# A change to a kernel

A Trainium2 kernel in raw Bass. Each change is traced through the code before it is run; then its result is given, and at the end why.

## The inputs

The reference program's inputs, by name, type and shape:

~~~text
x: float32 [128, 64, 128]
ctx_1024: float32 [128, 64, 128]
L0_attn_Wq: float32 [128, 1024]
L0_attn_bq: float32 [1024]
L0_attn_Wk: float32 [128, 1024]
L0_attn_bk: float32 [1024]
L0_attn_Wv: float32 [128, 1024]
L0_attn_bv: float32 [1024]
L0_attn_Wproj: float32 [1024, 128]
L0_attn_bproj: float32 [128]
L0_attn_wq_feat: float32 [64, 32]
L0_attn_wk_feat: float32 [64, 32]
L0_xattn_Wq: float32 [128, 128]
L0_xattn_bq: float32 [128]
L0_xattn_Wk: float32 [128, 128]
L0_xattn_bk: float32 [128]
L0_xattn_Wv: float32 [128, 128]
L0_xattn_bv: float32 [128]
L0_xattn_Wo: float32 [128, 128]
L0_xattn_bo: float32 [128]
L0_ffn_W_fc: float32 [512, 128]
L0_ffn_ln_w: float32 [512]
L0_ffn_ln_b: float32 [512]
L0_ffn_W_proj: float32 [128, 512]
~~~

## The kernel

This version passes the check below. Parts that the changes do not touch are left out, as marked.

~~~python
import numpy as np
import concourse.bass as bass
from concourse import mybir
from contextlib import ExitStack
NB = 128
T = 64
D = 128
NG = 16
H = 16
SMALL1 = (0, 64, 128, 136, 144, 176)
SMALL2 = (0, 128, 132, 260, 388, 516, 644, 772, 773, 774, 778, 781, 785, 913)
class Passed:
    def __init__(self, e):
        self.e, self.value = e, {}
    def wait_ge(self, sem, value):
        if self.value.get(sem.name, 0) < value:
# ... lines 17 to 23 stand in the diff
q3@0 gam biasA g4+@0 g5@0 split@1 xb@0 loadc@0 g6@0 g7@0 c0+@0 dT@0 c1+@0 loadx@1 loadx@2 c2+@0 c3@0 xw c4@0 c5+@0 c6@0 c7+@0 bias2 bc0@0 csplit@0
bias3 sbar
"""
PERIOD = """
k0 k1 down0@4 down1@4 k2 score0@2 split@-1 loadc score1@2 o0@1 o1@1 rows@2 st1@1 g0+ g1+ g2+ g3 ap2@3 down2@4 k3 down3@4 ab2@3 q0 prob0@2 prob1@2 st3@4
ap1@1 ap3@4 c0+ c1 pv0@2 x1s@1 ab1@1 ks gs0@3 c2 gs1@3 pv1@2 stat@3 up0@3 up1@3 up2@3 up3@3 q1 gh0@3 oturn0@2 cs0@2 kst q2 cs1@2 oturn1@2 q3 g4 g5 g6
# ... lines 30 to 44 stand in the diff
    on_act, word = word.endswith("+"), word.rstrip("+")
    name = word if word in WHOLE else word.rstrip("0123456789")
    return name, int(word[len(name):] or 0), int(lag or 0), on_act
def plan():
    at = []
    for name, t, n, on_act in map(step, HEAD.split()):
        at.append((name, n, t, on_act))
    for n in range(1, NG - 1):
        for name, t, lag, on_act in map(step, PERIOD.split()):
            if 0 <= n - lag < NG:
                at.append((name, n - lag, t, on_act))
    for name, t, n, on_act in map(step, TAIL.split()):
        at.append((name, NG - n, t, on_act))
    return at
def decoder_kernel(nc, a, out):
# ... lines 60 to 62 left out
    two = range(2)
    with ExitStack() as ctx:
        def sb(name, cols, dt=F32, parts=128):
            return ctx.enter_context(nc.sbuf_tensor(name, [parts, cols], dt))
        def sem(name):
            return ctx.enter_context(nc.semaphore("s_" + name))
# ... lines 69 to 74 stand in the diff
        uses = {}
        for name, s, t, _ in PLAN:
            for i in range(WIDE.get(name, 1) if name in BANKED else 0):
                uses[name, s, WIDE.get(name, 1) * t + i] = (len(uses) % 8, len(uses) // 8 + 1)
        def filled(name, s, t=0):
            b, n = uses[name, s, t]
            return full[b], n
        def emptied(name, s, t=0):
            b, n = uses[name, s, t]
            return empty[b], n
        Qm, Kg, PT, kp = [sb(f"Qm{i}", 2048) for i in two], sb("Kg", 2048), [sb(f"PT{i}", 2048) for i in two], sb("kp", 2048)
        gall, yo = sb("gall", 2048), [sb(f"yo{i}", 512) for i in two]
        g = [gall[:, 512 * t:512 * t + 512] for t in range(4)]
        xs, xT, cxT = [sb(f"xs{i}", 512) for i in two], sb("xT", 512), sb("cxT", 512)
# ... lines 89 to 94 left out
        ident, lnw, xWq, xWk, xWv, xWo, xbv, xbq, xbk, jm, bm, hm, pick = [small2[:, SMALL2[i]:SMALL2[i + 1]] for i in range(13)]
# ... lines 96 to 100 left out
        nbeta, biasA, bias2, bias3 = sb("nbeta", 128), sb("biasA", 128), sb("bias2", 128), sb("bias3", 128)
        tfc, tpj, pick16, bqm, bkm = sb("tfc", 512, F16), sb("tpj", 512, F16), sb("pick16", 128, F16), sb("bqm", 4), sb("bkm", 4)
# ... lines 103 to 105 left out
        qT, xb = sb("qT", 2048), sb("xb", 512)
# ... lines 107 to 110 left out
        x1s, x1h = sb("x1s", 1024, F16), x1T[:, :].bitcast(F16)
        xWh, xWl = sb("xWh", 512, F16), sb("xWl", 512, F16)
        xWqh, xWkh, xWvh, xWoh = [xWh[:, 128 * i:128 * i + 128] for i in range(4)]
        xWql, xWkl, xWvl, xWol = [xWl[:, 128 * i:128 * i + 128] for i in range(4)]
        cxs = sb("cxs", 1024, F16)
        Km, Vblk = [sb(f"Km{i}", 512) for i in two], [sb(f"Vblk{i}", 2048) for i in two]
        Qu, OT = sb("Qu", 512), [sb(f"OT{i}", 512) for i in two]
        mx, Mrow, M2 = [sb(f"mx{i}", 64) for i in two], [sb(f"Mrow{i}", 128, F16, 64) for i in two], [sb(f"M2{i}", 1024, F16) for i in two]
        rs, cn, cT = [sb(f"rs{i}", 32) for i in two], [sb(f"cn{i}", 256) for i in two], [sb(f"cT{i}", 512, F16) for i in two]
        cs = [sb(f"cs{i}", 512, F16) for i in two]
        x2 = [sb(f"x2{i}", 512) for i in two]
        x2s, x2T = sb("x2s", 1024, F16), sb("x2T", 1024, F16)
# ... lines 123 to 129 stand in the diff
        s_xT, s_sel = sem("xT_loaded"), sem("sel")
        s_xs, s_cx = [sem(f"xs{i}_loaded") for i in two], sem("cxT_loaded")
        s_mrow = [sem(f"M{i}_spread") for i in two]
        s_y = [sem(f"y{i}_stored") for i in two]
        s_const, s_zero = sem("constants"), sem("zeros")
        s_hi = {k: sem(k + "_hi") for k in ("wq", "wk")}
        s_rows, s_prep = sem("prep_rows"), sem("prep_ternary")
        s_xh, s_xl = sem("xh"), sem("xl")
        s_De, s_Dv, s_Dblk, s_xb = sem("D_eps"), sem("Dv"), sem("Dblk"), sem("xb")
        s_x1b, s_x2b = sem("x1_biased"), sem("x2_biased")
        s_qm, s_rs = sem("Q_masked"), sem("rs")
        s_nr, s_ms, s_x2c = sem("mean_rstd"), sem("mean_part"), sem("x2_less_mean")
        s_ch, s_cl, s_cT = sem("c_hi"), sem("c_lo"), [sem(f"c{t}_transposed") for t in two]
        s_xwh, s_xwl = sem("xW_hi"), sem("xW_lo")
# ... lines 144 to 150 stand in the diff
        ZEROS = 6
        K4 = KSz[:, 0:1024].rearrange("p (b g c) -> p b g c", b=8, g=4)
        Kown = [KSz[:, 256 * t:256 * t + 288].rearrange("p (b g c) -> p g b c", b=2, g=4)[:, :, :, 0:4] for t in range(4)]
        qG = qT[:, :].rearrange("p (g t n) -> p t g n", g=4, t=4)
        def tile(t, w=128):
            return slice(t * w, t * w + w)
        def pe_program(e):
            w = Passed(e)
            def start(name, s, t=0):
                b, n = uses[name, s, t]
                if n > 1:
                    w.wait_ge(empty[b], n - 1)
                return bank[b], full[b]
# ... lines 164 to 178 left out
            def mh(c2):
# ... lines 180 to 186 left out
                        m = e.matmul(bank[uses["mh", 0, c][0]][:, tile(k)], WvT[r, tile(i)], Wpj[r, tile(i)], start=True, stop=True)
# ... lines 188 to 208 left out
            def gam():
# ... lines 210 to 212 left out
            def sbar():
# ... lines 214 to 218 left out
            def kexp(s, t):
# ... lines 220 to 225 left out
            def qexp(s, g_):
# ... lines 227 to 268 left out
            def gmat(s, b):
# ... lines 270 to 274 left out
            def cmat(s, b):
# ... lines 276 to 284 left out
            def outp(s, half):
# ... lines 286 to 304 left out
            def flip(s):
# ... lines 306 to 310 left out
            def kproj(s):
                bk, done = start("kproj", s)
                w.wait_ge(s_xwl, 1)
# ... lines 314 to 317 left out
            def qproj(s):
                bk, done = start("qproj", s)
                if s in flipped:
                    w.wait_ge(*emptied("flip", s))
                    e.matmul(bk[:, :], xWq[:, :], x1T[:, :], start=True, stop=True).then_inc(done, 1)
                else:
                    w.wait_ge(s_xwl, 1)
# ... lines 325 to 328 left out
            def vproj(s):
                bk, done = start("vproj", s)
                w.wait_ge(s_xwl, 1)
# ... lines 332 to 335 left out
                    m = e.matmul(bk[:, tile(t)], cxs[:, tile(4 + t)], xWvh[:, :], start=False, stop=True)
                m.then_inc(done, 1)
            def score(s, tp):
# ... lines 339 to 345 stand in the diff
                        bk, done = start("score", s, 4 * tp + j)
                        rows = slice(32 * j, 32 * j + 32)
                        for bb in two:
                            b, k = 4 * tp + 2 * bb + t2, 4 * tp + 2 * t2 + bb
                            m = e.matmul(bk[64 * bb:64 * bb + 64, tile(t2, 256)], Qu[rows, tile(b, 64)],
                                         Kg[rows, :].rearrange(by_head, g=4)[:, :, tile(k, 64)], start=True, stop=True)
                        if t2 == 1:
                            m.then_inc(done, 1)
            def rows(s):
                bk, done = start("rows", s)
                for i in range(8):
                    w.wait_ge(*emptied("score", s, i))
                e.transpose(bk[0:64, 0:128], mx[s % 2][:, :], ident[:, :]).then_inc(done, 1)
            def prob(s, tp):
                p = s % 2
# ... lines 361 to 366 stand in the diff
                    for bb in two:
                        e.matmul(bk[64 * bb:64 * bb + 64, :], pick16[32 * j:32 * j + 2, tile(bb, 64)], M2[p][32 * j:32 * j + 2, tile(tp, 512)], start=True, stop=False)
                for t2 in two:
                    for j in range(4):
                        bk, done = start("prob", s, 4 * tp + j)
                        rows = slice(32 * j, 32 * j + 32)
# ... lines 373 to 378 left out
            def pv(s, tp):
                bk, done = start("pv", s, tp)
                w.wait_ge(s_zero, ZEROS)
                w.wait_ge(*emptied("vproj", s))
                for j in range(4):
                    w.wait_ge(*emptied("prob", s, 4 * tp + j))
                for t2 in two:
                    for hh in range(H):
                        g_, j = hh // 4, hh % 4
                        c0 = 512 * j + 256 * t2 + 64 * g_
                        m = e.matmul(bk[32 * j:32 * j + 32, tile(2 * g_ + t2, 64)], V3[s % 2][:, 32 * tp + 16 * t2 + hh, :], PT[tp][:, c0:c0 + 64],
                                     start=True, stop=True)
                m.then_inc(done, 1)
            def oturn(s, tp):
                bk, done = start("oturn", s, tp)
                w.wait_ge(*emptied("pv", s, tp))
# ... lines 395 to 408 stand in the diff
                for t in range(4):
                    w.wait_ge(s_ln["2"], 4 * s + t + 1)
                    m = e.transpose(bk[:, tile(t)], x2[s % 2][:, tile(t)], ident[:, :])
                m.then_inc(done, 1)
# ... lines 413 to 440 stand in the diff
                    fold("wq", WqT, fq, s_WqT)
                elif name == "wk":
                    fold("wk", WkT, fk, s_WkT)
                elif name == "wb":
                    fold_bias()
                elif name == "mh":
# ... lines 447 to 453 left out
                elif name == "gam":
                    gam()
                elif name == "bias3":
                    acc("bias3", lnb, tpr, None, 4)
                elif name == "sbar":
                    sbar()
                elif name in ("ks", "kst", "dT", "bc", "flip", "kproj", "qproj", "vproj", "rows", "flip3"):
# ... lines 461 to 467 stand in the diff
                bk = bank[uses[name, s, t][0]][0:parts, 0:cols]
                w.wait_ge(*filled(name, s, t))
                src = bk if shape is None else bk.rearrange(shape, k=4)
                e.activation(dst, src, ACT.Copy, scale=scale).then_inc(emptied(name, s, t)[0], 1)
            def hi(name, dst):
                w.wait_ge(*filled(name, 0))
                e.activation(dst[:, :], bank[uses[name, 0, 0][0]][:, :], ACT.Copy).then_inc(s_hi[name], 1)
            def mh(c2):
# ... lines 476 to 478 left out
            def nbeta_():
                w.wait_ge(*filled("nbeta", 0))
                e.activation(nb, bank[uses["nbeta", 0, 0][0]][:, 0:128], ACT.Copy)
                copy("nbeta", 0, 0, nbeta[:, :], cols=128, scale=-1e-6)
            def kexp(s, t):
# ... lines 484 to 486 left out
                e.activation(kp[:, tile(t, 512)], bank[uses["k", s, t][0]][:, :], ACT.Exp).then_inc(emptied("k", s, t)[0], 1)
            def qexp(s, g_):
                w.wait_ge(*filled("q", s, g_))
                w.wait_ge(*emptied("wb", 0))
                if s > 0:
                    w.wait_ge(*filled("o", s - 1, 3))
                e.activation(qT[:, tile(g_, 512)], bank[uses["q", s, g_][0]][:, :], ACT.Exp, bias=qb[:, g_:g_ + 1]).then_inc(emptied("q", s, g_)[0], 1)
            def ksum(s):
                if s > 0:
                    w.wait_ge(*filled("kst", s - 1))
                copy("ks", s, 0, KS[:, :])
            def gmat(s, b):
# ... lines 499 to 503 left out
            def cmat(s, b):
# ... lines 505 to 507 left out
            def xw():
                w.wait_ge(s_small2, 16)
                e.activation(xWh[:, :], xWall, ACT.Copy).then_inc(s_xwh, 1)
            def x1hi(s):
                w.wait_ge(s_ln["1"], 4 * s + 4)
                if s > 0:
                    w.wait_ge(s_x1T, 16 * s)
                e.activation(x1s[:, 0:512], x1[s % 2][:, :], ACT.Copy).then_inc(s_x1h, 1)
            def flip(s):
                if s > 0:
                    w.wait_ge(*filled("qproj", s - 1))
                copy("flip", s, 0, x1T[:, :])
            def kproj(s):
                w.wait_ge(s_const, 5)
                if s > 1:
                    w.wait_ge(*filled("prob", s - 2, 7))
                w.wait_ge(*filled("kproj", s))
                bk = bank[uses["kproj", s, 0][0]]
                e.activation(Km[s % 2][:, :], bk[:, :], ACT.Identity, bias=xbk[:, 0:1])
                if s > 0:
                    w.wait_ge(*filled("score", s - 1, 7))
                for g_ in range(4):
                    m = e.activation(Kg[:, tile(g_, 512)], bk[:, :], ACT.Identity, scale=hm[:, g_:g_ + 1], bias=bkm[:, g_:g_ + 1])
                m.then_inc(emptied("kproj", s)[0], 1)
            def qproj(s):
                p = s % 2
                w.wait_ge(s_const, 4)
                if s > 1:
                    w.wait_ge(*filled("prob", s - 2, 7))
# ... lines 537 to 543 stand in the diff
            def vproj(s):
                p = s % 2
                w.wait_ge(s_zero, ZEROS)
                if s > 1:
                    w.wait_ge(*filled("pv", s - 2, 1))
                w.wait_ge(*filled("vproj", s))
                b3 = bank[uses["vproj", s, 0][0]][:, :].rearrange("p (n c) -> p n c", c=8)
                e.activation(V3[p][0:64, :, 0:8], b3[0:64], ACT.Copy)
                e.activation(V3[p][64:128, :, 9:17], b3[64:128], ACT.Copy).then_inc(emptied("vproj", s)[0], 1)
            def rows(s):
# ... lines 554 to 556 left out
            def prob(s, tp):
                w.wait_ge(*filled("prob", s, 4 * tp))
                if s > 0:
                    w.wait_ge(*filled("pv", s - 1, tp))
                else:
                    w.wait_ge(*emptied("biasA", 0))
                    w.wait_ge(*emptied("bias2", 0))
                    w.wait_ge(*emptied("nbeta", 0))
                for j in range(4):
                    i = 4 * tp + j
                    w.wait_ge(*filled("prob", s, i))
                    e.activation(PT[tp][:, tile(j, 512)], bank[uses["prob", s, i][0]][:, :], ACT.Exp, scale=SM).then_inc(emptied("prob", s, i)[0], 1)
            def pv(s, tp):
                if s > 0:
                    w.wait_ge(*filled("oturn", s - 1, tp))
                copy("pv", s, tp, OT[tp][:, :])
            def chi(s, tp):
                w.wait_ge(*emptied("oturn", s, tp))
                if s > 0:
                    w.wait_ge(s_cT[tp], 16 * s)
                e.activation(cs[tp][:, 0:256], cn[tp][:, :], ACT.Copy).then_inc(s_ch, 1)
            def flip3(s):
# ... lines 579 to 601 stand in the diff
                    w.wait_ge(s_gT[t - 2], 16 * (s + 1))
                elif s > 0:
                    w.wait_ge(s_gT[t + 2], 16 * s)
                e.activation(gs[t % 2][:, 0:512], g[t][:, :], ACT.Copy).then_inc(s_gh, 1)
            for name, s, t, on_act in PLAN:
                if name == "wq":
# ... lines 608 to 618 left out
                elif name in ("biasA", "bias2", "bias3"):
                    copy(name, 0, 0, {"biasA": biasA, "bias2": bias2, "bias3": bias3}[name][:, :], cols=128)
                elif name == "sbar":
                    for k in ("wq", "wk", "wb"):
                        w.wait_ge(*emptied(k, 0))
                    copy("sbar", 0, 0, Sneg, cols=128, scale=-1.0)
                elif name == "nbeta":
# ... lines 626 to 637 stand in the diff
                e.memset(ones[:, :], 1.0).then_inc(s_const, 1)
                e.memset(mhalf[:, :], -0.5).then_inc(s_const, 1)
                e.memset(KSz[:, :], 0.0).then_inc(s_const, 1)
            def lo(name, dst):
                w.wait_ge(s_hi[name], 1)
                e.tensor_tensor(dst[1][:, :], bank[uses[name, 0, 0][0]][:, :], dst[0][:, :], ALU.subtract).then_inc(emptied(name, 0)[0], 1)
            def xw():
                w.wait_ge(s_xwh, 1)
                w.wait_ge(s_small2, 16)
                e.tensor_tensor(xWl[:, :], xWall, xWh[:, :], ALU.subtract).then_inc(s_xwl, 1)
            def sel_():
                w.wait_ge(s_const, 1)
                w.wait_ge(s_small2, 16)
                e.tensor_scalar(sel, ones[:, :], bm[:, 2:3], None, ALU.mult).then_inc(s_sel, 1)
            def bias_cols():
                w.wait_ge(*filled("wb", 0))
                e.tensor_copy(qb[:, :], bank[uses["wb", 0, 0][0]][:, 0:4]).then_inc(emptied("wb", 0)[0], 1)
            def gam():
# ... lines 656 to 660 left out
                w.wait_ge(*filled("gam", 0))
                e.tensor_scalar(hg[:, 0:2], bk[:, 0:2], 1.0 / 65536, 1e-6, ALU.mult, ALU.add).then_inc(emptied("gam", 0)[0], 1)
                w.wait_ge(*emptied("gam", 0))
                e.tensor_scalar(hg[:, 2:4], hg[:, 0:2], -0.5, None, ALU.mult).then_inc(s_prep, 1)
                w.wait_ge(s_prep, 1)
                e.tensor_scalar(hg[:, 0:2], hg[:, 0:2], 0.5, None, ALU.mult).then_inc(s_rows, 1)
# ... lines 667 to 683 left out
                e.tensor_copy(KS[:, :], bank[uses["ks", s, 0][0]][:, :]).then_inc(emptied("ks", s)[0], 1)
            def flip(s):
# ... lines 686 to 688 left out
                e.tensor_copy(x1T[:, :], bank[uses["flip", s, 0][0]][:, :]).then_inc(emptied("flip", s)[0], 1)
            def pv(s, tp):
# ... lines 691 to 693 left out
                e.tensor_copy(OT[tp][:, :], bank[uses["pv", s, tp][0]][:, :]).then_inc(emptied("pv", s, tp)[0], 1)
# ... lines 695 to 706 left out
            def denom(s):
# ... lines 708 to 710 left out
                e.tensor_scalar(De[:, :], bank[uses["dT", s, 0][0]][:, 0:64], 1e-6, None, ALU.add).then_inc(emptied("dT", s)[0], 1)
                w.wait_ge(*emptied("dT", s))
# ... lines 713 to 715 left out
            def broadcast(s):
                for g_ in range(4):
                    w.wait_ge(*emptied("q", s, g_))
                for t in range(4):
                    w.wait_ge(*filled("bc", s, t))
                    e.tensor_tensor(qG[:, t], qG[:, t], bank[uses["bc", s, t][0]][:, :].rearrange("p (g n) -> p g n", g=4),
                                    ALU.mult).then_inc(emptied("bc", s, t)[0], 1)
            def gmat(s, b):
# ... lines 724 to 728 left out
                e.tensor_copy(GT[b % 4][:, :], bank[uses["g", s, b][0]][:, :]).then_inc(emptied("g", s, b)[0], 1)
            def cmat(s, b):
# ... lines 731 to 733 left out
                e.tensor_copy(Cb[b][:, :], bank[uses["c", s, b][0]][:, :]).then_inc(emptied("c", s, b)[0], 1)
            def outp(s, half):
                p = s % 2
                w.wait_ge(s_xb, s + 1)
                if s > 1:
                    w.wait_ge(*emptied("proj", s - 2, 1))
                for t in (2 * half, 2 * half + 1):
                    w.wait_ge(*filled("o", s, t))
# ... lines 742 to 747 stand in the diff
                if s > 0:
                    w.wait_ge(s_rstd[k], s)
                if s > 0 and k == "4":
                    w.wait_ge(s_nr, s)
                for t in range(4):
                    e.bn_aggr(mv[k][:, 2 * t:2 * t + 2], st[k][:, 6 * t:6 * t + 6]).then_inc(s_mv[k], 1)
                w.wait_ge(s_mv[k], 4 * s + 4)
            def apply(k, s, x):
                w.wait_ge(s_rstd[k], s + 1)
                for t in range(4):
                    e.tensor_scalar(x[:, tile(t)], x[:, tile(t)], mv[k][:, 2 * t:2 * t + 1], rstd[k][:, t:t + 1], ALU.subtract, ALU.mult).then_inc(s_ln[k], 1)
            def qproj(s):
# ... lines 760 to 764 left out
                m.then_inc(emptied("qproj", s)[0], 1)
            def score(s, tp):
                if s > 1:
                    w.wait_ge(*filled("rows", s - 2))
                for j in range(4):
                    i = 4 * tp + j
                    c0 = 16 * j + 8 * tp
                    w.wait_ge(*filled("score", s, i))
                    e.tensor_reduce(mx[s % 2][:, c0:c0 + 8], bank[uses["score", s, i][0]][:, :].rearrange("p (n k) -> p n k", k=64), AX.X, ALU.max).then_inc(emptied("score", s, i)[0], 1)
            def oturn(s, tp):
                n = 2 * s + tp + 1
                b3 = bank[uses["oturn", s, tp][0]][:, :].rearrange("p (m c) -> p m c", c=32)
                to = cn[tp][:, :].rearrange("p (b m c) -> p m b c", b=2, m=16)
                r3 = rs[tp][:, :].rearrange("p (m b) -> p m b", b=2)
                w.wait_ge(*filled("oturn", s, tp))
                e.reciprocal(r3, b3[:, :, 8:18:9]).then_inc(s_rs, 1)
# ... lines 781 to 784 left out
                e.tensor_tensor(to, own, r3.unsqueeze(3).to_broadcast([128, 16, 2, 8]), ALU.mult).then_inc(emptied("oturn", s, tp)[0], 1)
            def proj(s, tp):
                p = s % 2
                w.wait_ge(s_x1b, s + 1)
                if s > 1:
                    w.wait_ge(*emptied("down", s - 2, 3))
                w.wait_ge(*filled("proj", s, tp))
                e.tensor_tensor(x2[p][:, tile(tp, 256)], bank[uses["proj", s, tp][0]][:, 0:256], x1[s % 2][:, tile(tp, 256)], ALU.add).then_inc(emptied("proj", s, tp)[0], 1)
# ... lines 793 to 808 stand in the diff
                w.wait_ge(s_x2c, s + 1)
                if s > 1:
                    w.wait_ge(s_y[p], 16 * (s // 2))
# ... lines 812 to 817 stand in the diff
                    lo("wq", Wqf)
                elif name == "wk":
                    lo("wk", Wkf)
                elif name == "wb":
                    bias_cols()
                elif name == "gam":
                    gam()
                elif name == "xw":
                    xw()
                elif name == "nbeta":
# ... lines 828 to 835 stand in the diff
                    x, ready = {"st1": (x1, "o"), "st2": (x2, "proj"), "st3": (yo, "down")}[name]
                    stats(name[2], s, [x[s % 2][:, tile(i)] for i in range(4)], ready)
                elif name in ("ap1", "ap2", "ap3"):
                    apply(name[2], s, {"ap1": x1, "ap2": x2, "ap3": yo}[name][s % 2])
                elif name == "flip3":
                    flip3(s)
                elif name == "stat":
# ... lines 843 to 850 stand in the diff
                for i in two:
                    n = 3 * i
                    w.wait_ge(s_zero, n)
                    e.memset(Vblk[i][:, :], 0.0).then_inc(s_zero, 1)
# ... lines 855 to 859 left out
            def split(s):
                p = s % 2
                w.wait_ge(s_xT, 16 * (s + 1))
                if s > 1:
                    w.wait_ge(*filled("q", s - 2, 3))
                e.tensor_copy(xh[p][:, :], xT[:, :]).then_inc(s_xh, 1)
                w.wait_ge(s_xh, s + 1)
                e.tensor_tensor(xl[p][:, :], xT[:, :], xh[p][:, :], ALU.subtract).then_inc(s_xl, 1)
            def csplit(s):
                w.wait_ge(s_cx, 16 * (s + 1))
                if s > 0:
                    w.wait_ge(*filled("kproj", s - 1))
                    w.wait_ge(*filled("vproj", s - 1))
                e.tensor_copy(cxs[:, 0:512], cxT[:, :]).then_inc(s_cxh, 1)
                w.wait_ge(s_cxh, s + 1)
                e.tensor_tensor(cxs[:, 512:1024], cxT[:, :], cxs[:, 0:512], ALU.subtract).then_inc(s_cxl, 1)
# ... lines 876 to 884 left out
            def denom(s):
# ... lines 886 to 889 left out
                e.tensor_tensor(Dblk[:, :].rearrange("p (b n) -> p b n", b=2), Dv[:, :].unsqueeze(1).to_broadcast([128, 2, 64]),
                                bm[:, 0:2].unsqueeze(2).to_broadcast([128, 2, 64]), ALU.mult).then_inc(s_Dblk, 1)
            def root(k, s):
                w.wait_ge(s_mv[k], 4 * s + 4)
                e.tensor_scalar(ve[k][:, :], mv[k][:, 1::2], 1e-5, 1.0, ALU.add, ALU.mult).then_inc(s_ve[k], 1)
# ... lines 895 to 897 left out
            def st(k, s):
                if s > 0:
                    w.wait_ge(s_ln[k], 4 * s)
                root(k, s)
            def x1lo(s):
                w.wait_ge(s_ln["1"], 4 * s + 4)
                w.wait_ge(s_x1h, s + 1)
                e.tensor_tensor(x1s[:, 512:1024], x1[s % 2][:, :], x1s[:, 0:512], ALU.subtract).then_inc(s_x1l, 1)
            def ab1(s):
                w.wait_ge(s_ln["1"], 4 * s + 4)
                w.wait_ge(*emptied("bias2", 0))
                if s in flipped:
                    w.wait_ge(*filled("flip", s))
                else:
                    w.wait_ge(s_x1l, s + 1)
                addbias(x1[s % 2], x1[s % 2], bias2).then_inc(s_x1b, 1)
            def ap2(s):
                x = x2[s % 2]
                w.wait_ge(s_ln["2"], 4 * s + 4)
                if s > 0:
                    w.wait_ge(s_x2T, 16 * s)
                e.tensor_copy(x2s[:, 0:512], x[:, :]).then_inc(s_x2h, 1)
                w.wait_ge(s_x2h, s + 1)
                e.tensor_tensor(x2s[:, 512:1024], x[:, :], x2s[:, 0:512], ALU.subtract).then_inc(s_x2l, 1)
            def ab2(s):
                if s in by_pe:
                    w.wait_ge(*filled("flip3", s))
                    w.wait_ge(s_ln["2"], 4 * s + 4)
                else:
                    w.wait_ge(s_x2l, s + 1)
                w.wait_ge(*emptied("bias3", 0))
                addbias(x2[s % 2], x2[s % 2], bias3).then_inc(s_x2b, 1)
            def gscale(s, t):
                w.wait_ge(s_Wff, 32)
                w.wait_ge(s_st["4"], 4 * s + t + 1)
                e.tensor_tensor(g[t][:, :], g[t][:, :], lnr[:, :], ALU.mult).then_inc(s_gs, 1)
            def glo(s, t):
                w.wait_ge(s_gh, 4 * s + t + 1)
                w.wait_ge(s_gs, 4 * s + t + 1)
                e.tensor_tensor(gs[t % 2][:, 512:1024], g[t][:, :], gs[t % 2][:, 0:512], ALU.subtract).then_inc(s_gl, 1)
            def stat(s):
                if s > 0:
                    w.wait_ge(*emptied("down", s - 1, 3))
                root("4", s)
                w.wait_ge(s_rstd["4"], s + 1)
                e.tensor_tensor(nr[:, :], mv["4"][:, 0::2], rstd["4"][:, :], ALU.mult).then_inc(s_nr, 1)
                w.wait_ge(s_nr, s + 1)
                w.wait_ge(*emptied("sbar", 0))
                w.wait_ge(s_x2b, s + 1)
                w.wait_ge(s_x2T, 16 * min(s + 1, NG - len(by_pe)))
                e.tensor_tensor(ms.rearrange("p (t d) -> p t d", t=4), Sneg.unsqueeze(1).to_broadcast([128, 4, 128]),
# ... lines 949 to 954 stand in the diff
                e.tensor_tensor(cs[tp][:, 256:512], cn[tp][:, :], cs[tp][:, 0:256], ALU.subtract).then_inc(s_cl, 1)
            for name, s, t, on_act in PLAN:
                if name == "zeros":
# ... lines 958 to 963 stand in the diff
                    {"gs": gscale, "gl": glo, "cs": clo}[name](s, t)
        def sp_program(e):
            w = Passed(e)
# ... lines 967 to 984 left out
            def loadx(s):
                p = s % 2
                if s > 0:
                    w.wait_ge(s_xl, s)
                e.dma_start(xT[:, :], a["xT"][s]).then_inc(s_xT, 16)
# ... lines 990 to 993 left out
            def loadc(s):
# ... lines 995 to 997 left out
            def rows(s):
                p = s % 2
                if s > 1:
                    w.wait_ge(*filled("prob", s - 2, 7))
                w.wait_ge(*emptied("rows", s))
                for bb in two:
                    e.dma_start(M2[p][bb:128:32, :].rearrange("p (m n) -> p m n", n=64), Mrow[p][:, tile(bb, 64)]).then_inc(s_mrow[p], 16)
            def x1turn(s):
                w.wait_ge(s_x1l, s + 1)
                if s > 0:
                    w.wait_ge(*filled("qproj", s - 1))
                e.dma_start(x1h[:, :].rearrange("p (n c) -> p n c", n=8), x1s[:, :], transpose=True).then_inc(s_x1T, 16)
            def ap2(s):
                w.wait_ge(s_x2l, s + 1)
                if s > 0:
                    w.wait_ge(*filled("up", s - 1, 3))
                e.dma_start(x2T[:, :].rearrange("p (n c) -> p n c", n=8), x2s[:, :], transpose=True).then_inc(s_x2T, 16)
            def glo(s, t):
                w.wait_ge(s_gl, 4 * s + t + 1)
                if s > 0:
                    w.wait_ge(*filled("down", s - 1, t))
                e.dma_start(gT[t][:, :].rearrange("p (n c) -> p n c", n=8), gs[t % 2][:, :], transpose=True).then_inc(s_gT[t], 16)
            def cturn(s, tp):
                w.wait_ge(s_cl, 2 * s + tp + 1)
                if s > 0:
                    w.wait_ge(*filled("proj", s - 1, tp))
# ... lines 1024 to 1031 stand in the diff
                elif name in ("loadx", "loadc", "rows", "ap3") or name == "ap2" and s not in by_pe:
                    {"loadx": loadx, "loadc": loadc, "rows": rows, "ap2": ap2, "ap3": ap3}[name](s)
                elif name == "x1s":
                    x1turn(s)
                elif name == "gl":
                    glo(s, t)
# ... lines 1038 to 1044 stand in the diff
            sp_program(e)
        @block.gpsimd
        def _(e):
            pool_program(e)
        @block.scalar
        def _(e):
            act_program(e)
        @block.vector
        def _(e):
            dve_program(e)
        @block.tensor
        def _(e):
# ... lines 1057 to 1069 left out
def kernel(**inputs):
# ... lines 1071 to 1097 left out
    xb = [w[f"L0_xattn_b{k}"].reshape(4, 4, 8).transpose(1, 2, 0).reshape(128, 1) for k in "qk"]
# ... lines 1099 to 1117 left out
~~~

## The check

Each version is built for the chip and then run in the instruction-level simulator with its race detector on. The run must end, and the outputs must be finite and agree with the reference within bounds. A version can fail by a data race, a semaphore race, a deadlock, NaN or inf, wrong values, a read of memory that it has not written, or a refusal by the build. The simulator fills memory that was never written with NaN and refuses most reads of bytes that still belong to an earlier tile.

## Change 1, to the kernel above

~~~diff
--- before.py
+++ after.py
@@ -17,7 +17,7 @@
             self.e.wait_ge(sem, value)
             self.value[sem.name] = value
 WIDE = {"score": 4, "prob": 4, "mh": 2, "bc": 4, "o": 2}
-BANKED = "k q ks kst dT bc g c o flip kproj vproj qproj score rows prob pv oturn proj flip3 up turn down wq wk wb mh biasA bias2 nbeta gam bias3 sbar".split()
+BANKED = "k q ks kst dT bc g c o flip kproj vproj qproj score rows prob pv oturn cturn proj flip3 up turn down wq wk wb mh biasA bias2 nbeta gam bias3 sbar".split()
 WHOLE = "small1 small2 x1s flip3 ab1 ab2 st1 st2 st3 ap1 ap2 ap3 bias2 bias3".split()
 HEAD = """
 wb wk wq k0@0 small1 k1@0 zeros WkT k2@0 WqT split@0 k3@0 q0@0 q1@0 ks@0 g0+@0 g1+@0 loadx@0 mh0 mh1 Wvp g2+@0 g3+@0 bv q2@0 small2 kst@0 Wff nbeta
@@ -30,15 +30,15 @@
 gs2@3 gl0@3 g7 gh1@3 qproj@1 gl1@3 kproj@1 c3 dT c4+ c5 c6 gs3@3 c7+ proj0@2 csplit proj1@2 vproj@1 xb gh2@3 st2@2 gl2@3 loadx@-2 gl3@3 gh3@3 bc0
 """
 TAIL = """
-k0@1 k1@1 score0@3 ap2@4 k2@1 ab2@4 kproj@2 xb@1 score1@3 o0@2 o1@2 st1@2 rows@3 g0+@1 gs0@4 g1@1 down0@5 down1@5 down2@5 up0@4 up1@4 ap1@2 down3@5 up2@4
-up3@4 x1s@2 k3@1 stat@4 g2@1 g3@1 prob0@3 c0@1 gh0@4 gs1@4 c1@1 loadc@1 prob1@3 c2@1 qproj@2 ks+@1 gl0@4 pv0+@3 gs2@4 gh1@4 gs3@4 gl1@4 pv1+@3 q0@1
-cs0@3 kst@1 oturn0@3 q1@1 cs1@3 oturn1@3 gl2@4 ab1@2 csplit@1 gh2@4 down0@4 score0@2 gl3@4 score1@2 gh3@4 c3+@1 vproj@2 proj0@3 q2@1 q3@1 proj1@3
+k0@1 k1@1 score0@3 ap2@4 k2@1 ab2@4 kproj@2 xb@1 score1@3 o0@2 o1@2 st1@2 rows@3 g0+@1 gs0@4 g1@1 down0@5 down1@5 down2@5 up0@4 up1@4 ap1@2 down3@5
+up2@4 up3@4 x1s@2 k3@1 stat@4 g2@1 g3@1 prob0@3 c0@1 gh0@4 gs1@4 c1@1 loadc@1 prob1@3 c2@1 qproj@2 ks+@1 gl0@4 pv0+@3 gs2@4 gh1@4 gs3@4 gl1@4 pv1+@3
+q0@1 cs0@3 kst@1 oturn0@3 q1@1 cs1@3 oturn1@3 gl2@4 ab1@2 csplit@1 gh2@4 down0@4 score0@2 gl3@4 score1@2 gh3@4 c3+@1 vproj@2 proj0@3 q2@1 q3@1 proj1@3
 st2@3 down1@4 rows@2 g4+@1 g5+@1 g6@1 ap2@3 g7+@1 c4@1 dT@1 c5@1 c6@1 down2@4 prob0@2 st3@5 bc0@1 ab2@3 c7@1 gs0@3 up0@3 down3@4 up1@3 stat@3 ap3@5
 up2@3 up3@3 kproj@1 o0@1 o1@1 st1@1 st3@4 vproj@1 pv0+@2 gs1@3 gh0@3 prob1@2 ap1@1 gs2@3 cs0@2 flip@1 oturn0@2 gl0@3 qproj@1 pv1+@2 oturn1@2 score0@1
 score1@1 down0@3 gh1@3 proj0@2 gl1@3 gl2@3 down1@3 gh2@3 cs1@2 gh3@3 gs3@3 rows@1 down2@3 proj1@2 gl3@3 prob0@1 prob1@1 st2@2 ap2@2 ap3@4 ab2@2
-down3@3 st3@3 flip3@2 pv0+@1 pv1@1 oturn0@1 up0@2 ab1@1 cs0@1 up1@2 oturn1@1 cs1@1 stat@2 ap3@3 up2@2 up3@2 proj0@1 proj1@1 st2@1 turn0@2 turn1@2
-turn2@2 ap2@1 turn3@2 flip3@1 down0@2 down1@2 down2@2 ab2@1 down3@2 st3@2 up0@1 up1@1 stat@1 up2@1 up3@1 turn0@1 turn1@1 turn2@1 turn3@1 ap3@2 down0@1
-down1@1 down2@1 down3@1 st3@1 ap3@1
+down3@3 st3@3 tw@1 flip3@2 pv0+@1 pv1@1 oturn0@1 up0@2 ab1@1 cturn0@1 up1@2 oturn1@1 cturn1@1 stat@2 ap3@3 up2@2 up3@2 proj0@1 proj1@1 st2@1 turn0@2
+turn1@2 turn2@2 ap2@1 turn3@2 flip3@1 down0@2 down1@2 down2@2 ab2@1 down3@2 st3@2 up0@1 up1@1 stat@1 up2@1 up3@1 turn0@1 turn1@1 turn2@1 turn3@1 ap3@2
+down0@1 down1@1 down2@1 down3@1 st3@1 ap3@1
 """
 def step(word):
     word, _, lag = word.partition("@")
@@ -69,6 +69,7 @@
         PLAN = plan()
         flipped = {s for name, s, t, _ in PLAN if name == "flip"}
         by_pe = sorted({s for name, s, t, _ in PLAN if name == "turn"})
+        cross_by_pe = {s for name, s, t, _ in PLAN if name == "cturn"}
         bank = [ctx.enter_context(nc.psum_tensor(f"bank{i}", [128, 512], F32)) for i in range(8)]
         full = [sem(f"bank{i}_full") for i in range(8)]
         empty = [sem(f"bank{i}_empty") for i in range(8)]
@@ -123,7 +124,7 @@
         ms = x2s[:, :].bitcast(F32)
         gs, gTs, lnr = [sb(f"gs{i}", 1024, F16) for i in two], sb("gT", 4096, F16), sb("lnr", 512)
         gT = [gTs[:, 1024 * t:1024 * t + 1024] for t in range(4)]
-        gTc = [gTs[:, :].rearrange("p (t h c n) -> p t h c n", t=4, h=2, c=4)[:, :, :, c, :] for c in range(4)]
+        gT32, cT32, tpw = [v.bitcast(F32) for v in gT], [v[:, :].bitcast(F32) for v in cT], xT
         st, mv, ve, rstd = [{k: sb(n + k, c) for k in "1234"} for n, c in (("st", 24), ("mv", 8), ("ve", 4), ("rstd", 4))]
         V3 = [v[:, :].rearrange("p (n c) -> p n c", c=32) for v in Vblk]
         s_small1, s_WkT, s_WqT, s_Wvp, s_small2, s_Wff, s_bv = [sem(n + "_loaded") for n in ("small1", "WkT", "WqT", "Wvp", "small2", "Wff", "bv")]
@@ -144,7 +145,7 @@
         s_cxh, s_cxl = sem("ctx_hi"), sem("ctx_lo")
         s_x1h, s_x1l, s_x1T = sem("x1_hi"), sem("x1_lo"), sem("x1_transposed")
         s_x2h, s_x2l, s_x2T = sem("x2_hi"), sem("x2_lo"), sem("x2_transposed")
-        s_x2hp, s_ghp = sem("x2_hi_by_pe"), sem("gT_hi_by_pe")
+        s_x2hp, s_x2lp, s_tpw, s_qu = sem("x2_hi_by_pe"), sem("x2_lo_by_pe"), sem("W_proj_scaled"), sem("Q_unmasked")
         s_gs, s_gh, s_gl, s_gT = sem("g_scaled"), sem("g_hi"), sem("g_lo"), [sem(f"g{t}_transposed") for t in range(4)]
         by_head = "p (g n) -> p g n"
         s_st, s_mv, s_ve, s_rstd, s_ln = [{k: sem(f"ln{k}_{n}") for k in "1234"} for n in ("stats", "mean", "var_eps", "rstd", "done")]
@@ -339,7 +340,7 @@
                 p = s % 2
                 for j in range(4):
                     bk, done = start("score", s, 4 * tp + j)
-                w.wait_ge(*emptied("qproj", s))
+                w.wait_ge(s_qu, s + 1)
                 w.wait_ge(*emptied("kproj", s))
                 for t2 in two:
                     for j in range(4):
@@ -361,6 +362,7 @@
                 for j in range(4):
                     bk, done = start("prob", s, 4 * tp + j)
                 w.wait_ge(s_prep, 6)
+                w.wait_ge(*emptied("qproj", s))
                 w.wait_ge(s_mrow[p], 32 * (s // 2 + 1))
                 for j in range(4):
                     bk, done = start("prob", s, 4 * tp + j)
@@ -395,14 +397,25 @@
                 for k in range(4):
                     m = e.transpose(bk[:, tile(k)], OT[tp][:, tile(k)], ident[:, :])
                 m.then_inc(done, 1)
+            def cturn(s, tp):
+                bk, done = start("cturn", s, tp)
+                w.wait_ge(*emptied("oturn", s, tp))
+                for bb in two:
+                    m = e.transpose(bk[:, tile(bb)], cn[tp][:, tile(bb)], ident[:, :])
+                m.then_inc(done, 1)
             def proj(s, tp):
                 bk, done = start("proj", s, tp)
-                w.wait_ge(s_xwl, 1)
-                w.wait_ge(s_cT[tp], 16 * (s + 1))
-                for bb in two:
-                    e.matmul(bk[:, tile(bb)], cT[tp][:, tile(bb)], xWoh[:, :], start=True, stop=False)
-                    e.matmul(bk[:, tile(bb)], cT[tp][:, tile(2 + bb)], xWoh[:, :], start=False, stop=False)
-                    m = e.matmul(bk[:, tile(bb)], cT[tp][:, tile(bb)], xWol[:, :], start=False, stop=True)
+                if s in cross_by_pe:
+                    w.wait_ge(*emptied("cturn", s, tp))
+                    for bb in two:
+                        m = e.matmul(bk[:, tile(bb)], cT32[tp][:, tile(bb)], xWo[:, :], start=True, stop=True)
+                else:
+                    w.wait_ge(s_xwl, 1)
+                    w.wait_ge(s_cT[tp], 16 * (s + 1))
+                    for bb in two:
+                        e.matmul(bk[:, tile(bb)], cT[tp][:, tile(bb)], xWoh[:, :], start=True, stop=False)
+                        e.matmul(bk[:, tile(bb)], cT[tp][:, tile(2 + bb)], xWoh[:, :], start=False, stop=False)
+                        m = e.matmul(bk[:, tile(bb)], cT[tp][:, tile(bb)], xWol[:, :], start=False, stop=True)
                 m.then_inc(done, 1)
             def flip3(s):
                 bk, done = start("flip3", s)
@@ -413,28 +426,32 @@
             def up(s, t):
                 bk, done = start("up", s, t)
                 w.wait_ge(s_prep, 6)
-                if s in by_pe:
+                if s in by_pe and t < 2:
+                    w.wait_ge(s_x2lp, by_pe.index(s) + 1)
+                elif s in by_pe:
                     w.wait_ge(*emptied("flip3", s))
                 else:
                     w.wait_ge(s_x2T, 16 * (s + 1))
                 e.matmul(bk[:, :], x2T[:, tile(t)], tfc[:, :], start=True, stop=False)
                 e.matmul(bk[:, :], x2T[:, tile(4 + t)], tfc[:, :], start=False, stop=True).then_inc(done, 1)
-            def turn(s, c):
-                bk, done = start("turn", s, c)
-                for t in range(4):
-                    w.wait_ge(*emptied("up", s, t))
-                    m = e.transpose(bk[:, tile(t)], g[t][:, tile(c)], ident[:, :])
+            def turn(s, t):
+                bk, done = start("turn", s, t)
+                w.wait_ge(*emptied("up", s, t))
+                for c in range(4):
+                    m = e.transpose(bk[:, tile(c)], g[t][:, tile(c)], ident[:, :])
                 m.then_inc(done, 1)
             def down(s, t):
                 bk, done = start("down", s, t)
                 if s in by_pe:
+                    w.wait_ge(s_tpw, 1)
+                    w.wait_ge(*emptied("turn", s, t))
                     for c in range(4):
-                        w.wait_ge(*emptied("turn", s, c))
+                        m = e.matmul(bk[:, 0:128], gT32[t][:, tile(c)], tpw[:, tile(c)], start=(c == 0), stop=(c == 3))
                 else:
                     w.wait_ge(s_gT[t], 16 * (s + 1))
-                for c in range(4):
-                    e.matmul(bk[:, 0:128], gT[t][:, tile(c)], tpj[:, tile(c)], start=(c == 0), stop=False)
-                    m = e.matmul(bk[:, 0:128], gT[t][:, tile(4 + c)], tpj[:, tile(c)], start=False, stop=(c == 3))
+                    for c in range(4):
+                        e.matmul(bk[:, 0:128], gT[t][:, tile(c)], tpj[:, tile(c)], start=(c == 0), stop=False)
+                        m = e.matmul(bk[:, 0:128], gT[t][:, tile(4 + c)], tpj[:, tile(c)], start=False, stop=(c == 3))
                 m.then_inc(done, 1)
             for name, s, t, on_act in PLAN:
                 if name == "wq":
@@ -461,7 +478,7 @@
                     {"ks": ksum, "kst": ksum_turn, "dT": denom, "bc": broadcast, "flip": flip, "kproj": kproj, "qproj": qproj, "vproj": vproj, "rows": rows, "flip3": flip3}[name](s)
                 elif name in BANKED:
                     {"k": kexp, "q": qexp, "g": gmat, "c": cmat, "o": outp, "score": score, "prob": prob, "pv": pv,
-                     "oturn": oturn, "proj": proj, "up": up, "turn": turn, "down": down}[name](s, t)
+                     "oturn": oturn, "cturn": cturn, "proj": proj, "up": up, "turn": turn, "down": down}[name](s, t)
         def act_program(e):
             w = Passed(e)
             def copy(name, s, t, dst, parts=128, cols=512, scale=1.0, shape=None):
@@ -537,7 +554,7 @@
                 w.wait_ge(*filled("qproj", s))
                 if s > 0:
                     w.wait_ge(*filled("score", s - 1, 7))
-                e.activation(Qu[:, :], bank[uses["qproj", s, 0][0]][:, :], ACT.Identity, bias=xbq[:, 0:1])
+                e.activation(Qu[:, :], bank[uses["qproj", s, 0][0]][:, :], ACT.Identity, bias=xbq[:, 0:1]).then_inc(s_qu, 1)
                 for g_ in two:
                     m = e.activation(Qm[p][:, tile(g_, 512)], bank[uses["qproj", s, 0][0]][:, :], ACT.Identity, scale=hm[:, g_:g_ + 1], bias=bqm[:, g_:g_ + 1])
                 m.then_inc(s_qm, 1)
@@ -579,23 +596,26 @@
                 if s > 0:
                     w.wait_ge(*filled("up", s - 1, 3))
                 w.wait_ge(*filled("flip3", s))
-                e.activation(x2T[:, 0:512], bank[uses["flip3", s, 0][0]][:, :], ACT.Copy).then_inc(s_x2hp, 1)
+                for h in two:
+                    e.activation(x2T[:, tile(h, 256)], bank[uses["flip3", s, 0][0]][:, tile(h, 256)], ACT.Copy).then_inc(s_x2hp, 1)
             def up(s, t):
                 w.wait_ge(*filled("up", s, t))
                 if s == 0:
                     w.wait_ge(*emptied("bias3", 0))
                     w.wait_ge(*emptied("sbar", 0))
                 elif s - 1 in by_pe:
-                    w.wait_ge(*filled("turn", s - 1, 3))
+                    w.wait_ge(*filled("turn", s - 1, t))
                 else:
                     w.wait_ge(s_gl, 4 * s - 3 + t)
                 e.activation(g[t][:, :], bank[uses["up", s, t][0]][:, :], ACT.Gelu).then_inc(emptied("up", s, t)[0], 1)
-            def turn(s, c):
-                if s > 0:
-                    w.wait_ge(*filled("down", s - 1, 3))
-                w.wait_ge(*filled("turn", s, c))
-                b3 = bank[uses["turn", s, c][0]][:, :].rearrange("p (t n) -> p t n", t=4)
-                e.activation(gTc[c][:, :, 0, :], b3, ACT.Copy, scale=lnw[:, c:c + 1]).then_inc(s_ghp, 1)
+            def cturn(s, tp):
+                if s > 0:
+                    w.wait_ge(*filled("proj", s - 1, tp))
+                copy("cturn", s, tp, cT32[tp][:, :], cols=256)
+            def turn(s, t):
+                if s > 0:
+                    w.wait_ge(*filled("down", s - 1, t))
+                copy("turn", s, t, gT32[t][:, :])
             def ghi(s, t):
                 w.wait_ge(s_gs, 4 * s + t + 1)
                 if t > 1:
@@ -626,12 +646,12 @@
                     nbeta_()
                 elif name in ("kproj", "qproj", "vproj", "rows", "flip3"):
                     {"kproj": kproj, "qproj": qproj, "vproj": vproj, "rows": rows, "flip3": flip3}[name](s)
-                elif name in ("k", "q", "prob", "up", "gh", "turn"):
-                    {"k": kexp, "q": qexp, "prob": prob, "up": up, "gh": ghi, "turn": turn}[name](s, t)
+                elif name in ("k", "q", "prob", "up", "gh"):
+                    {"k": kexp, "q": qexp, "prob": prob, "up": up, "gh": ghi}[name](s, t)
                 elif on_act and name in ("ks", "flip"):
                     {"ks": ksum, "flip": flip}[name](s)
                 elif on_act:
-                    {"g": gmat, "c": cmat, "pv": pv}[name](s, t)
+                    {"g": gmat, "c": cmat, "pv": pv, "cturn": cturn, "turn": turn}[name](s, t)
         def dve_program(e):
             w = Passed(e)
             def constants_():
@@ -742,6 +762,8 @@
                     e.tensor_tensor(x1[p][:, tile(t)], bank[uses["o", s, t][0]][:, 0:128], xb[:, tile(t)], ALU.add).then_inc(emptied("o", s, t)[0], 1)
             def stats(k, s, x, ready):
                 for t in range(4):
+                    if k == "3" and s == NG - 1:
+                        continue
                     w.wait_ge(*emptied(ready, s, t // 2 if ready == "proj" else t))
                     e.bn_stats(st[k][:, 6 * t:6 * t + 6], x[t]).then_inc(s_st[k], 1)
                 w.wait_ge(s_st[k], 4 * s + 4)
@@ -793,16 +815,24 @@
             def flip3(s):
                 if s > 0:
                     w.wait_ge(*filled("up", s - 1, 3))
-                w.wait_ge(s_x2hp, by_pe.index(s) + 1)
-                e.tensor_tensor(x2T[:, 512:1024], bank[uses["flip3", s, 0][0]][:, :], x2T[:, 0:512], ALU.subtract).then_inc(emptied("flip3", s)[0], 1)
+                for h in two:
+                    w.wait_ge(s_x2hp, 2 * by_pe.index(s) + h + 1)
+                    m = e.tensor_tensor(x2T[:, tile(2 + h, 256)], bank[uses["flip3", s, 0][0]][:, tile(h, 256)], x2T[:, tile(h, 256)], ALU.subtract)
+                    m.then_inc(emptied("flip3", s)[0] if h else s_x2lp, 1)
             def stat(s):
                 if s > 0:
                     w.wait_ge(*emptied("down", s - 1, 3))
                 stats("4", s, [g[t][:, :] for t in range(4)], "up")
-            def turn(s, c):
-                w.wait_ge(s_ghp, 4 * by_pe.index(s) + c + 1)
-                b3 = bank[uses["turn", s, c][0]][:, :].rearrange("p (t n) -> p t n", t=4)
-                e.scalar_tensor_tensor(gTc[c][:, :, 1, :], b3, lnw[:, c:c + 1], gTc[c][:, :, 0, :], ALU.mult, ALU.subtract).then_inc(emptied("turn", s, c)[0], 1)
+            def cturn(s, tp):
+                if s > 0:
+                    w.wait_ge(*filled("proj", s - 1, tp))
+                w.wait_ge(*filled("cturn", s, tp))
+                e.tensor_copy(cT32[tp][:, :], bank[uses["cturn", s, tp][0]][:, 0:256]).then_inc(emptied("cturn", s, tp)[0], 1)
+            def turn(s, t):
+                if s > 0:
+                    w.wait_ge(*filled("down", s - 1, t))
+                w.wait_ge(*filled("turn", s, t))
+                e.tensor_copy(gT32[t][:, :], bank[uses["turn", s, t][0]][:, :]).then_inc(emptied("turn", s, t)[0], 1)
             def down(s, t):
                 p = s % 2
                 w.wait_ge(s_rstd["4"], s + 1)
@@ -812,6 +842,9 @@
                 w.wait_ge(*filled("down", s, t))
                 e.scalar_tensor_tensor(yo[p][:, tile(t)], bank[uses["down", s, t][0]][:, 0:128], rstd["4"][:, t:t + 1], x2[p][:, tile(t)],
                                        ALU.mult, ALU.add).then_inc(emptied("down", s, t)[0], 1)
+                if s == NG - 1:
+                    w.wait_ge(*emptied("down", s, t))
+                    e.bn_stats(st["3"][:, 6 * t:6 * t + 6], yo[p][:, tile(t)]).then_inc(s_st["3"], 1)
             constants_()
             for name, s, t, on_act in PLAN:
                 if name == "wq":
@@ -828,8 +861,8 @@
                     sel_()
                 elif not on_act and name in ("ks", "flip"):
                     {"ks": ksum, "flip": flip}[name](s)
-                elif not on_act and name in ("g", "c", "pv"):
-                    {"g": gmat, "c": cmat, "pv": pv}[name](s, t)
+                elif not on_act and name in ("g", "c", "pv", "cturn", "turn"):
+                    {"g": gmat, "c": cmat, "pv": pv, "cturn": cturn, "turn": turn}[name](s, t)
                 elif name == "qproj":
                     qproj(s)
                 elif name in ("st1", "st2", "st3"):
@@ -843,8 +876,8 @@
                     stat(s)
                 elif name in ("kst", "dT", "bc"):
                     {"kst": ksum_turn, "dT": denom, "bc": broadcast}[name](s)
-                elif name in ("bc", "o", "score", "oturn", "proj", "turn", "down"):
-                    {"o": outp, "score": score, "oturn": oturn, "proj": proj, "turn": turn, "down": down}[name](s, t)
+                elif name in ("bc", "o", "score", "oturn", "proj", "down"):
+                    {"o": outp, "score": score, "oturn": oturn, "proj": proj, "down": down}[name](s, t)
         def pool_program(e):
             w = Passed(e)
             def zeros():
@@ -949,6 +982,11 @@
                                 nr[:, :].unsqueeze(2).to_broadcast([128, 4, 128]), ALU.mult).then_inc(s_ms, 1)
                 w.wait_ge(s_ms, s + 1)
                 e.tensor_tensor(x2[s % 2][:, :], x2[s % 2][:, :], ms, ALU.add).then_inc(s_x2c, 1)
+            def scaled(s):
+                w.wait_ge(s_prep, 6)
+                w.wait_ge(s_xl, s + 1)
+                e.tensor_tensor(tpw[:, :].rearrange("p (c n) -> p c n", c=4), tpj[:, :].rearrange("p (c n) -> p c n", c=4),
+                                lnw[:, :].unsqueeze(2).to_broadcast([128, 4, 128]), ALU.mult).then_inc(s_tpw, 1)
             def clo(s, tp):
                 w.wait_ge(*emptied("oturn", s, tp))
                 w.wait_ge(s_ch, 2 * s + tp + 1)
@@ -958,6 +996,8 @@
                     zeros()
                 elif name in ("st1", "st2", "st3"):
                     st(name[2], s)
+                elif name == "tw":
+                    scaled(s)
                 elif name in ("split", "csplit", "xb", "dT", "x1s", "ab1", "ab2", "stat") or name == "ap2" and s not in by_pe:
                     {"split": split, "csplit": csplit, "xb": xbias, "dT": denom, "x1s": x1lo, "ab1": ab1, "ap2": ap2, "ab2": ab2, "stat": stat}[name](s)
                 elif name in ("gs", "gl", "cs"):
@@ -1024,8 +1064,14 @@
                 e.dma_start(cT[tp][:, :].rearrange("p (n c) -> p n c", n=4), cs[tp][:, :], transpose=True).then_inc(s_cT[tp], 16)
             def ap3(s):
                 p = s % 2
+                if s == NG - 1:
+                    w.wait_ge(s_ln["3"], 4 * s + 2)
+                    e.dma_start(out[s][:, 0:256], yo[p][:, 0:256]).then_inc(s_y[p], 16)
                 w.wait_ge(s_ln["3"], 4 * s + 4)
-                e.dma_start(out[s], yo[p][:, :]).then_inc(s_y[p], 16)
+                if s < NG - 1:
+                    e.dma_start(out[s], yo[p][:, :]).then_inc(s_y[p], 16)
+                else:
+                    e.dma_start(out[s][:, 256:512], yo[p][:, 256:512]).then_inc(s_y[p], 16)
             for name, s, t, on_act in PLAN:
                 if name in ("small1", "WkT", "WqT", "Wvp", "small2", "Wff", "bv"):
                     weights(name)
@@ -1038,7 +1084,7 @@
                 elif name == "cs":
                     cturn(s, t)
             for p in two:
-                w.wait_ge(s_y[p], 16 * (NG // 2))
+                w.wait_ge(s_y[p], 16 * (NG // 2 + p))
         block = ctx.enter_context(nc.Block())
         @block.sync
         def _(e):
~~~

### Trace

1. Hunks, in order.
- `BANKED` gains "cturn". TAIL gains `tw@1`, and `cs0@1`, `cs1@1` become `cturn0@1`, `cturn1@1` (s=15).
- New names: `cross_by_pe`={15}, fp32 views `gT32` (512 columns), `cT32` (256), `tpw`=`xT`; semaphores `s_x2lp`, `s_tpw`, `s_qu`. `gTc` and `s_ghp` go.
- PE: `score` waits `s_qu`; `prob` waits `emptied("qproj")`; new `cturn`; fp32 branches in `proj` and `down`; `up` has split waits; `turn` works per t.
- ACT: the `Qu` write increments `s_qu`; `flip3` is in halves; `up` waits turn t; new `cturn`/`turn`.
- DVE: `stats` skips k=3, s=15; `flip3` is in halves; `cturn`/`turn` are copies; `bn_stats` goes inside `down`.
- Pool: `scaled`. SP: the last store is split and the final `s_y` wait changes.

2. Sets. `turn@2`, `turn@1` give `by_pe`=[14,15]. No `turn` or `cturn` word carries "+", so DVE evacuates them and the ACT versions are never called. All scalar_tensor_tensor and ACT readers of the turn banks go, leaving one reader per bank.

3. `s_qu`. ACT increments once per s; PE `score` waits s+1 (1, 8, 16 for s=0, 7, 15). `score` reads only `Qu` and `Kg`. `Qm` is covered by the new `w.wait_ge(*emptied("qproj", s))` in `prob`. The next write of `Qu` waits `filled("score", s - 1, 7)`. The qproj bank is freed only by DVE's `emptied("qproj", s)`, which `start` still demands before reuse. Each wait value belongs to exactly one activation.

4. `cturn`, s=15. PE waits `emptied("oturn", 15, tp)`, carried by the write of `cn[tp]`. Two fp32 128×128 transposes fill columns 0:256. DVE waits `filled("proj", 14, tp)`, the last PE read of `cT[tp]`, which itself followed `s_cT[tp]`≥240, then copies 256 columns. `proj` waits `emptied("cturn")`. Could PE overwrite... PE only reads `cn`; DVE's rewrite of `cn` does not occur after s=15. `xWo` is a slice of `small2`; PE already waited `s_xwl`, which DVE incremented after `s_small2`≥16. fp32 matmul has a printed precedent in form, `e.matmul(bk[:, :], xWq[:, :], x1T[:, :]...)`, and both operands here are fp32 in SBUF. DMA layout check: `cT` tile n is the transpose of `cs` columns 128n.., so hi tile bb equals `cn` tile bb transposed, matching `cT32` tile bb. No `s_ch`, `s_cT` wait for s=15 remains, since those waits sit in `cs` steps and the else branch.

5. `flip3` halves: is there a PSUM bank conflict? ACT issues h=0 (columns 0:256, `s_x2hp`→1 for s=14), then h=1 (columns 256:512, →2) with no wait between. DVE h=0 waits `s_x2hp >= 2*0+0+1 = 1`, then reads `bank[uses["flip3", s, 0][0]][:, tile(0, 256)]` on all 128 partitions. ACT h=1 reads `bank[...][:, tile(1, 256)]` of the same bank, all partitions. Nothing makes ACT h=1 wait for DVE h=0, and DVE h=0 waits only for ACT h=0. So a ScalarE read and a VectorE read of one bank and the same quadrants are unordered. The Trainium skill, "PSUM — Partial Sum Buffer", states that any two different engines on one bank × quadrant at once raise a collision, read against read included and at disjoint columns too. The old code closed this: one ACT read of the whole bank, DVE waiting for its completion. The new code opens it, for s=14 (values 1, 2) and s=15 (values 3, 4). Could another DVE wait imply ACT h=1 finished? DVE's other wait in `flip3` is `filled("up", 13, 3)`, a PE event earlier than flip3(14). Earlier DVE steps in plan order (`down3@3`, `st3@3`) wait only on events placed before flip3(14). The pair stays unordered on every schedule.

6. SBUF side of `flip3`. DVE h=0 reads `x2T[0:256]`, writes `[512:768]`; ACT h=1 writes `[256:512]`: disjoint. PE `up` t=0,1 reads tiles t and 4+t, columns 0:256 and 512:768, after `s_x2lp`≥1 (s=14) or 2 (s=15). t=2,3 waits `emptied("flip3")`, carried by h=1. The bank release by h=1 relies on DVE's FIFO order after h=0, both reads. Counts agree.

7. `turn`/`down`. PE `turn(s,t)` waits `emptied("up", s, t)`, the Gelu write of `g[t]`. ACT `up(15,t)` waits `filled("turn", 14, t)`; does it overwrite `g[t]` while DVE `stat(14)` reads it? Previously it waited turn(14,3) with no direct link to stats either. Chain: `up(15,t)` on PE follows `down(14,3)` and flip3(15); PE `up(15,0)` waits `s_x2lp`≥2, a DVE instruction after `stat@2` and after its wait `s_st["4"] >= 60`. ACT waits `filled("up",15,t)`, so the order holds. DVE `turn` writes `gT32[t]` after `filled("down", s-1, t)`, which for s=14 followed the DMA `s_gT[t]`≥224. `gT32[t]` tile c is `g[t]` tile c transposed, partitions being the feature within chunk c.

8. `scaled`. `tpw[p, c, n] = tpj[p, c, n] * lnw[p, c]`; `lnw` spans SMALL2 128:132, four columns, so the broadcast `[128,4,128]` fits, and it applies the same factor `lnw[:, c]` the old turn applied to the data. `xT` is overwritten after `s_xl`≥16, the last split's read; `loadx(15)` landed before that split. `s_prep`≥6 covers `tpj`, as in PE `up`. Pool saw `small2` loaded through `emptied("sbar")` chains in left-out lines; those lines are not printed. Order on Pool: `tw@1` precedes `ab1@1`; its waits are on early events, so no cycle. Operands are SBUF only.

9. `bn_stats` for k=3, s=15. In `down(15,t)` DVE waits `emptied("down",15,t)` and increments `s_st["3"]` from 60 to 64. `stats` skips the loop and waits 64. Overwrite of `st["3"]` versus `bn_aggr` of s=14: `st3@2` precedes `down0@1` and ends with `w.wait_ge(s_mv[k], 4 * s + 4)`, 60. Ordered.

10. Stores. `ap3(15)`, p=1: waits `s_ln["3"]`≥62 for columns 0:256 (t=0,1), ≥64 for 256:512. `s_y[1]` total: s=1..13 gives 7×16=112, plus 32 =144 =16×(8+1). `s_y[0]`: 128. Two DMAs share `s_y[1]`, but only the total 144 is waited on; DVE `down(15)` waits 112, before either is issued. The shape of `out[s]` is left out. Two extra bank uses shift the round-robin; `start` waits follow plan order, and each release is at the same plan step or its own chain.

11. Weighing. Steps 3, 4, 6 to 10 close on printed waits. Step 5 does not: ACT's second-half read and DVE's first-half read of the flip3 bank have no ordering edge, first at s=14, whatever the schedule. Whether the race detector flags a read-read pair at disjoint columns is the residual doubt; the check counts a PSUM bank conflict as a race. Forecast: a data race on the flip3 bank.

Verdict before the run: it fails with a data race (chance of passing: 27 in 100).

### Result

The version failed with a data race.

~~~text
PsumBankConflict: PSUM bank conflict (core 0): DVE READ(bank0) and the earlier Activation READ(bank0) both use PSUM bank 0, partitions 0-31, and nothing orders them: the earlier instruction is Activation instruction #708 and engine DVE is only synchronized with Activation instructions through #707.
Prior Instruction I-3343 : ACT Activation out=[dt.float16@x2T_set+256:[[1024, 128], [1, 256]]] in=[dt.float32@bank0_set+256:[[512, 128], [1, 256]], 0, 1, 0] func=ActivationFunctionType.Copy  update:S[s_x2_hi_by_pe]++1
Current Instruction I-5999 : DVE TensorTensor wait:S[s_x2_hi_by_pe]>=1 out=[dt.float16@x2T_set+512:[[1024, 128], [1, 256]]] in=[dt.float32@bank0_set:[[512, 128], [1, 256]], dt.float16@x2T_set:[[1024, 128], [1, 256]]] op=AluOpType.subtract  update:S[s_x2_lo_by_pe]++1
~~~

## Trying a fix

Step 5 found it: DVE's first half waits `s_x2_hi_by_pe` >= 1, covering Activation through #707, while #708 (I-3343) reads bank0 columns 256 on. DVE must wait for both ACT halves; only that wait needs raising. No other printed pair repeats the slip.

~~~diff
--- before.py
+++ after.py
@@ -817,5 +817,5 @@
                     w.wait_ge(*filled("up", s - 1, 3))
                 for h in two:
-                    w.wait_ge(s_x2hp, 2 * by_pe.index(s) + h + 1)
+                    w.wait_ge(s_x2hp, 2 * by_pe.index(s) + 2)
                     m = e.tensor_tensor(x2T[:, tile(2 + h, 256)], bank[uses["flip3", s, 0][0]][:, tile(h, 256)], x2T[:, tile(h, 256)], ALU.subtract)
                     m.then_inc(emptied("flip3", s)[0] if h else s_x2lp, 1)
~~~

The waits become 2 for s=14 and 4 for s=15, the exact totals of ACT's increments, so both ACT reads end before DVE's first read. ACT's second half waits for nothing from DVE, so no cycle arises. The split release through `s_x2lp` stays. The remaining risk is a second fault hidden behind this one, in the left-out lines, the new stores or the `xT` reuse; the trace closed those on printed waits. Chance of passing: 86 in 100.

The patched version passed the check.

The run confirms the raised wait under this check; it was not run on a chip. The patch cures the fault, giving up the overlap of DVE's first subtract with ACT's second copy; the split release through `s_x2lp` stays. "DVE must wait for both ACT halves" is too strong: ACT's second copy could wait for `s_x2lp` instead. "The trace closed those on printed waits" is false: steps 8 and 10 rested partly on left-out lines.

## Why change 1 failed

The rule that decides the case: two engines must not use one PSUM bank and 32-partition quadrant unordered, even for two reads at disjoint columns. The Trainium skill, "PSUM — Partial Sum Buffer", states it. In the passing kernel ACT read the whole bank in one instruction and DVE waited for that completion.

On a chip (not run), an overlap would, by that page, raise a collision error and can give wrong reads.

The trace in hindsight. Step 5 decided it and holds. Step 8 rested on left-out lines for Pool's ordering after the `small2` load and for `s_prep`≥6 covering `tpj` (PE `up`, which it cites, reads `tfc`, not `tpj`), and step 10 on the unprinted shape of `out[s]`. So step 11's sentence that steps 3, 4 and 6 to 10 close on printed waits is false. The first result settles step 11's doubt: the checker flags a read against a read at disjoint columns of one bank. The trace named no second fault, and the patched version showed none in the check.

To carry over. When two engines use one PSUM bank, as when an evacuation shared by ScalarE and VectorE is split into column halves, check that each engine's access to the bank is ordered against every access of the other engine to that bank and quadrant, reads included; disjoint columns do not separate them.
